# A change to a kernel

A Trainium2 kernel in Tile for eight cores. Each change is traced through the code before it is run; then its result is given, and at the end why.

## The inputs

From the reference program:

~~~python
kernel_name = 'mk_xattn_seq_d1_seqx_r4_fa4a87'
_drawn_inputs = setup_float32
def setup_float32(seed: int=0):
    np.random.seed(seed)
    _w = jnp.asarray
    def _rec_inputs():
        import jax
        import jax.numpy as jnp
        _rk = jax.random.key(0)
        x = -0.000125 + 0.9999 * jax.random.normal(jax.random.fold_in(_rk, 1), (16, 128, 1024), jnp.float32)
        _lenS = 128 - jax.random.randint(jax.random.fold_in(_rk, 7), (16,), 0, max(1, 128 // 4) + 1, jnp.int32)
        _lenS2 = 128 - jax.random.randint(jax.random.fold_in(_rk, 8), (16,), 0, max(1, 128 // 4) + 1, jnp.int32)
        _ctx_4096P = jax.random.normal(jax.random.fold_in(_rk, 11), (16, 16, 1024), jnp.float32)
        _ctx_4096c = jax.random.dirichlet(jax.random.fold_in(_rk, 511), 0.3 * jnp.ones((16,), jnp.float32), (16, 128))
        _ctx_4096t = jnp.einsum('bsk,bkd->bsd', _ctx_4096c, _ctx_4096P)
        _ctx_4096t = _ctx_4096t * jax.lax.rsqrt(jnp.mean(jnp.square(_ctx_4096t)) + 1e-12) * 0.953939
        ctx_4096 = -1.52775e-05 + 0.999936 * (_ctx_4096t + 0.3 * jax.random.normal(jax.random.fold_in(_rk, 611), (16, 128, 1024), jnp.float32))
        return (x, ctx_4096)
    x, ctx_4096 = _rec_inputs()
    def _L0_xattn_setup():
        import jax, jax.numpy as jnp
        import numpy as np
        B, C, N, H = (16, 128, 1024, 8)
        key = jax.random.key(0)
        ks = jax.random.split(key, 10)
        s = 0.02
        return {'rgb_emb': jax.random.normal(ks[0], (B, C, N), jnp.float32), 'geo_emb': jax.random.normal(ks[1], (B, C, N), jnp.float32), 'wq_rgb': jax.random.normal(ks[2], (C, C), jnp.float32) * s, 'wk_rgb': jax.random.normal(ks[3], (C, C), jnp.float32) * s, 'wv_rgb': jax.random.normal(ks[4], (C, C), jnp.float32) * s, 'wq_point': jax.random.normal(ks[5], (C, C), jnp.float32) * s, 'wk_point': jax.random.normal(ks[6], (C, C), jnp.float32) * s, 'wv_point': jax.random.normal(ks[7], (C, C), jnp.float32) * s, 'proj_r2p': jax.random.normal(ks[8], (C, C), jnp.float32) * s, 'proj_p2r': jax.random.normal(ks[9], (C, C), jnp.float32) * s}
    _L0_xattn_all = _L0_xattn_setup()
    _L0_xattn_in = {k: v for k, v in _L0_xattn_all.items() if k in ('wq_rgb', 'wk_rgb', 'wv_rgb', 'wq_point', 'wk_point', 'wv_point', 'proj_r2p', 'proj_p2r')}
    del _L0_xattn_all
    return {'x': x, 'ctx_4096': ctx_4096, 'L0_xattn_wq_rgb': _L0_xattn_in['wq_rgb'], 'L0_xattn_wk_rgb': _L0_xattn_in['wk_rgb'], 'L0_xattn_wv_rgb': _L0_xattn_in['wv_rgb'], 'L0_xattn_wq_point': _L0_xattn_in['wq_point'], 'L0_xattn_wk_point': _L0_xattn_in['wk_point'], 'L0_xattn_wv_point': _L0_xattn_in['wv_point'], 'L0_xattn_proj_r2p': _L0_xattn_in['proj_r2p'], 'L0_xattn_proj_p2r': _L0_xattn_in['proj_p2r']}
def setup_float32(seed=0):
    import zlib
    import numpy as np
    out = dict(_drawn_inputs(seed))
    spreads = {}
    factors = {'L0_xattn_wq_rgb': 8.0,
     'L0_xattn_wk_rgb': 8.0,
     'L0_xattn_wv_rgb': 5.733,
     'L0_xattn_wq_point': 8.0,
     'L0_xattn_wk_point': 8.0,
     'L0_xattn_wv_point': 6.041,
     'L0_xattn_proj_r2p': 5.559,
     'L0_xattn_proj_p2r': 5.836}
    for name, (base, spread) in spreads.items():
        noise = np.random.default_rng([zlib.crc32(name.encode()), seed]).standard_normal(out[name].shape)
        drawn = base * np.exp(spread * noise) if base else spread * noise
        out[name] = jnp.asarray(drawn.astype(out[name].dtype))
    for name, factor in factors.items():
        out[name] = (out[name] * factor).astype(out[name].dtype)
    return out
def setup_inputs():
    return {k: jnp.asarray(v).astype(jnp.bfloat16) for k, v in setup_float32(0).items()}
~~~

## The kernel

This version passes the check below.

~~~python
import itertools
import concourse.bass as bass
import concourse.tile as tile
from concourse import mybir
from concourse.libnrt import PhysicalAddress, TRN2_NUM_CORES_PER_NODE
from concourse.replica_groups import get_dma_mask_from_physical, logical_to_physical_core_id
BF = mybir.dt.bfloat16
F32 = mybir.dt.float32
ACTF = mybir.ActivationFunctionType
ALU = mybir.AluOpType
AX = mybir.AxisListType
ENG = mybir.EngineType
C, N, D = 128, 1024, 16
NB = 2
HALF = 512
BIG = -(2.0 ** 100)
def input_shard_spec():
    return {
        "x": (("core_a", "core_b", "hbm"), None, None),
        "ctx_4096": (("core_a", "core_b", "hbm"), None, None),
    }
def kernel(tc, ins, outs):
    nc = tc.nc
    x, g, out = ins["x"], ins["ctx_4096"], outs[0]
    W = {k[len("L0_xattn_"):]: v for k, v in ins.items() if k.startswith("L0_xattn_")}
    sl = [slice(0, HALF), slice(HALF, N)]
    quads = [slice(32 * q, 32 * q + 32) for q in range(4)]
    with (
        tc.sbuf_pool(name="const", bufs=1) as cp,
        tc.sbuf_pool(name="data", bufs=1) as dp,
        tc.psum_pool(name="bank", bufs=1) as pp,
    ):
        recv = [[dp.tile([C, N], BF, name=f"recv{r}_{b}") for b in range(NB)] for r in range(1, 8)]
        flat_recv = [t for row in recv for t in row]
        xs = [dp.tile([C, N], BF, name=f"x{b}") for b in range(NB)]
        gs = [dp.tile([C, N], BF, name=f"g{b}") for b in range(NB)]
        ot = [[dp.tile([C, HALF], BF, name=f"o{b}_{h}") for h in range(2)] for b in range(NB)]
        wt = {k: cp.tile([C, C], BF, name=f"n_{k}") for k in
              ("wq_rgb", "wk_rgb", "wk_point", "wq_point", "proj_p2r", "proj_r2p", "wv_point", "wv_rgb")}
        ident = cp.tile([C, C], BF, name="ident")
        mask = cp.tile([C, 2 * D], BF, name="mask")
        mfull = cp.tile([C, C], BF, name="mfull")
        junk = cp.tile([C, HALF], BF, name="junk")
        QK = [cp.tile([C, C], BF, name=f"QK{i}") for i in range(2)]
        KQ = cp.tile([C, 2, C], BF, name="KQ")
        PT = cp.tile([C, 2, C], BF, name="PT")
        sums = ((0, 0), (0, 1), (1, 0))
        xg = {bh: cp.tile([C, HALF], BF, name=f"xg{bh[0]}{bh[1]}") for bh in sums}
        VT = cp.tile([C, 2, C], BF, name="VT")
        groups = [
            [(1, 0, 0)], [(2, 0, 0)], [(1, 0, 1)], [(4, 0, 0)], [(5, 0, 0), (6, 0, 0)], [(3, 0, 0), (4, 0, 1)],
            [(5, 0, 1), (7, 0, 0), (2, 0, 1)], [(3, 0, 1)], [(6, 0, 1)], [(7, 0, 1)],
            [(1, 1, 0)], [(2, 1, 0), (4, 1, 0), (1, 1, 1)], [(5, 1, 0), (6, 1, 0), (3, 1, 0)],
            [(4, 1, 1), (5, 1, 1), (7, 1, 0)], [(2, 1, 1), (3, 1, 1)], [(6, 1, 1)], [(7, 1, 1)],
        ]
        sem_of = {p: i for i, gr in enumerate(groups) for p in gr}
        uid = itertools.count()
        def bank(i, shape, dt=F32):
            return pp.tile(shape, dt, name=f"bank{next(uid)}", offset=i * 2048)
        def dcopy(dst, src):
            nc.vector.tensor_copy(dst, src)
        def acopy(dst, src):
            nc.scalar.copy(dst, src)
        class Batch:
            def __init__(self, b):
                self.b = b
                t = lambda shape, nm, dt=BF: dp.tile(shape, dt, name=f"{nm}_{b}")
                self.xT = [t([C, 4, C], f"xT{h}") for h in range(2)]
                self.gT = ([t([C, 4, C], f"gT{h}") for h in range(2)] if b else
                           [t([C, 4, 4, 32], f"gT{h}") for h in range(2)])
                self.M = t([C, C], "M")
                self.T = [t([C, C], f"T{i}") for i in range(2)]
                self.nm = [t([C, 1], f"nm{i}", F32) for i in range(2)]
                self.ssum = [t([C, 1], f"ss{i}", F32) for i in range(2)]
                self.rs = [t([C, 1], f"rs{i}", F32) for i in range(2)]
                self.A = [t([C, 2 * D], f"A{i}") for i in range(2)]
                self.At = [t([C, 2 * D], f"At{i}") for i in range(2)]
                self.B = [t([C, C], f"B{i}") for i in range(2)]
                self.V = [[t([C, HALF], f"V{i}{h}") for h in range(2)] for i in range(2)]
                self.po, self.po_bank, self.pc, self.addend = {}, {}, {}, {}
            def tr(self, which, lo, n, bk):
                src = (xs, gs)[which][self.b]
                p = bank(bk, [C, n, C], BF)
                for k in range(n):
                    nc.tensor.transpose(p[:, k, :], src[:, (lo + k) * C:(lo + k + 1) * C], ident[:])
                return p
            def tr_rows(self, which, lo, rows, bks, pre=0):
                src = (xs, gs)[which][self.b]
                nt = C // rows // len(bks)
                ps = [bank(bk, [C, nt, 2 * HALF], BF) for bk in bks]
                for k in range(-pre, 4):
                    for r in range(C // rows):
                        rs = slice(rows * r, rows * r + rows)
                        d, t = ((512, junk[rs, 0:C]) if k < 0 else
                                (k * rows, src[rs, (lo + k) * C:(lo + k + 1) * C]))
                        nc.tensor.transpose(ps[r // nt][:, r % nt, d:d + rows], t, ident[rs, rs])
                return [p[:, :, 0:4 * rows].rearrange("p r (k q) -> p k r q", q=rows) for p in ps]
            def mm_M(self, pms, lo, n):
                for p, cs in zip(pms, (slice(0, 80), slice(80, C))):
                    for k in range(lo, lo + n):
                        nc.tensor.matmul(p[:], lhsT=self.xT[k // 4][:, k % 4, :], rhs=self.gT[k // 4][:, k % 4, cs],
                                         start=(k == 0), stop=(k == 7))
            def mm_M2(self, pms, lo, n):
                for p, qs in zip(pms, (slice(0, 3), slice(3, 4))):
                    for k in range(lo, lo + n):
                        nc.tensor.matmul(p[:], lhsT=self.xT[k // 4][:, k % 4, :], rhs=self.gT[k // 4][:, qs, k % 4, :],
                                         start=(k == 0), stop=(k == 7))
            def mm_T(self, i, bk):
                p = bank(bk, [C, C])
                nc.tensor.matmul(p[:], lhsT=self.M[:], rhs=QK[i][:], start=True, stop=True)
                return p
            def mm_mask(self, bk):
                p = bank(bk, [C, 2 * D])
                nc.tensor.matmul(p[:], lhsT=ident[:], rhs=mask[:], start=True, stop=False)
                return p
            def mm_S(self, i, p, masked=True):
                for q in quads:
                    if not masked:
                        nc.tensor.matmul(p[q, :], lhsT=ident[:, q], rhs=mask[:], start=True, stop=False)
                    l, r = (self.T[0][:, q], KQ[:, 0, q]) if i == 0 else (KQ[:, 1, q], self.T[1][:, q])
                    nc.tensor.matmul(p[q, :], lhsT=l, rhs=r, start=False, stop=True)
            def rmax(self, i, p):
                nc.vector.tensor_reduce(out=self.nm[i][:], in_=p[:], axis=AX.X, op=ALU.max, negate=True)
            def exp(self, i, p):
                nc.scalar.activation(out=self.A[i][:], in_=p[:], func=ACTF.Exp, bias=self.nm[i][:],
                                     accum_out=self.ssum[i][:])
            def tA(self, i):
                nc.vector.transpose(self.At[i][:], self.A[i][:])
            def recip(self, i):
                nc.vector.reciprocal(self.rs[i][:], self.ssum[i][:])
            def mm_B(self, i, bk):
                p = bank(bk, [C, C])
                for q in quads:
                    nc.tensor.matmul(p[q, :], lhsT=self.At[i][q, :], rhs=PT[q, i, :], start=True, stop=True)
                return p
            def evB(self, i, p):
                if i == 0:
                    nc.vector.tensor_scalar_mul(self.B[0][:], p[:], self.rs[0][:])
                else:
                    nc.scalar.activation(out=self.B[1][:], in_=p[:], func=ACTF.Copy, scale=self.rs[1][:])
            def mm_V(self, i, h, bk, part=None, into=None):
                r_ = (part if isinstance(part, slice) else
                      slice(0, HALF) if part is None else slice(part * 256, part * 256 + 256))
                s_ = slice(h * HALF + r_.start, h * HALF + r_.stop)
                p = bank(bk, [C, s_.stop - s_.start]) if into is None else into
                dst = p[:] if into is None else p[:, r_]
                nc.tensor.matmul(dst, lhsT=VT[:, i, :], rhs=(gs, xs)[i][self.b][:, s_], start=True, stop=True)
                return p
            def evV(self, eng, i, h, p, part=None):
                s_ = (part if isinstance(part, slice) else
                      slice(0, HALF) if part is None else slice(part * 256, part * 256 + 256))
                eng(self.V[i][h][:, s_], p[:, s_] if p.shape[-1] == HALF else p[:])
            def piece(self, name, h, c0, c1, bk):
                self.pc[name] = (h, slice(c0, c1))
                self.po_bank[name] = bk
            def resid(self, name, bare_x=False):
                h, cs = self.pc[name]
                w = cs.stop - cs.start
                full = slice(h * HALF + cs.start, h * HALF + cs.stop)
                self.po[name] = bank(self.po_bank[name], [C, w])
                if (self.b, h) in sums:
                    srcs = (xg[self.b, h][:, cs],)
                elif bare_x:
                    srcs, self.addend[name] = (gs[self.b][:, full],), xs[self.b][:, full]
                else:
                    srcs = (xs[self.b][:, full], gs[self.b][:, full])
                for i, src in enumerate(srcs):
                    nc.tensor.matmul(self.po[name][:], lhsT=ident[:], rhs=src, start=(i == 0), stop=False)
            def mm_out(self, names, order=(0, 1)):
                for i in order:
                    for name in names:
                        h, cs = self.pc[name]
                        first = name not in self.po
                        if first:
                            self.po[name] = bank(self.po_bank[name], [C, cs.stop - cs.start])
                            self.addend[name] = xg[self.b, h][:, cs]
                        nc.tensor.matmul(self.po[name][:], lhsT=self.B[i][:], rhs=self.V[i][h][:, cs],
                                         start=first, stop=(i == order[1]))
            def ev_out(self, eng, name):
                h, cs = self.pc[name]
                if name in self.addend:
                    nc.vector.tensor_tensor(out=ot[self.b][h][:, cs], in0=self.po[name][:], in1=self.addend[name],
                                            op=ALU.add)
                else:
                    eng(ot[self.b][h][:, cs], self.po[name][:])
        def wtr(names, bk):
            p = bank(bk, [C, len(names), C], BF)
            for i, k in enumerate(names):
                nc.tensor.transpose(p[:, i, :], wt[k][:], ident[:])
            return p
        def fill(n, cols=256):
            for _ in range(n):
                nc.tensor.matmul(pj[:, 0:cols], lhsT=junk[:, 0:C], rhs=junk[:, 0:cols], start=True, stop=True)
        with tc.manual_schedule(engines={ENG.PE, ENG.DVE, ENG.Activation, ENG.SP, ENG.Pool}):
            nc.sync.dma_start(out=xs[0][:, sl[0]], in_=x[0, :, sl[0]])
            nc.sync.dma_start(out=gs[0][:, sl[0]], in_=g[0, :, sl[0]])
            nc.sync.dma_start(out=xs[0][:, sl[1]], in_=x[0, :, sl[1]])
            nc.sync.dma_start(out=gs[0][:, sl[1]], in_=g[0, :, sl[1]])
            for k in ("wq_rgb", "wk_rgb", "wk_point", "wq_point", "proj_p2r"):
                nc.sync.dma_start(out=wt[k][:], in_=W[k][:, :])
            nc.sync.dma_start(out=xs[1][:], in_=x[1, :, :])
            nc.sync.dma_start(out=gs[1][:], in_=g[1, :, :])
            nc.scalar.preload_act_table(ACTF.Exp)
            nc.vector.memset(junk[:], 0.0)
            nc.vector.memset(ident[:], 0.0)
            nc.vector.memset(mfull[:], 0.0)
            nc.gpsimd.affine_select(out=ident[:], in_=ident[:], compare_op=ALU.not_equal, fill=1.0, base=0,
                                    pattern=[[-1, C]], channel_multiplier=1)
            m4 = mfull[:].rearrange("p (a b) -> p a b", b=D)
            nc.gpsimd.affine_select(out=m4, in_=m4, compare_op=ALU.is_ge, fill=BIG, base=0,
                                    pattern=[[-D, 8], [0, D]], channel_multiplier=1)
            nc.gpsimd.affine_select(out=m4, in_=m4, compare_op=ALU.is_ge, fill=BIG, base=D - 1,
                                    pattern=[[D, 8], [0, D]], channel_multiplier=-1)
            for k in ("wv_rgb", "wv_point", "proj_r2p"):
                nc.gpsimd.dma_start(out=wt[k][:], in_=W[k][:, :])
            def add_residuals(b, h):
                nc.gpsimd.tensor_tensor(out=xg[b, h][:], in0=xs[b][:, sl[h]], in1=gs[b][:, sl[h]], op=ALU.add)
            add_residuals(0, 0)
            add_residuals(0, 1)
            with tc.collective(replica_groups=[list(range(8))], shared_outs=[t[:] for t in flat_recv], sems=len(groups)) as cc:
                add_residuals(1, 0)
                pj = bank(6, [C, HALF])
                fill(3, 512)
                fill(1, 384)
                for q in quads:
                    nc.vector.tensor_copy(mask[q, :], mfull[q, q])
                a = Batch(0)
                for p in ((0, 0, 0, 114, 0), (1, 0, 114, 396, 3), (5, 0, 396, 512, 1), (2, 1, 0, 288, 7), (3, 1, 288, 416, 4), (4, 1, 416, 512, 6)):
                    a.piece(*p)
                def rows_of(t, n):
                    return t.rearrange("p k (r q) -> p k r q", r=n)
                (p,) = a.tr_rows(0, 0, 64, (0,))
                dcopy(rows_of(a.xT[0][:], 2), p)
                p, p_ = a.tr_rows(1, 0, 64, (2, 3), 3)
                dcopy(a.gT[0][:, 0:2], p[:, :, 0].rearrange("p k (n q) -> p n k q", q=32))
                acopy(a.gT[0][:, 2:4], p_[:, :, 0].rearrange("p k (n q) -> p n k q", q=32))
                (p,) = a.tr_rows(0, 4, 64, (4,), 3)
                dcopy(rows_of(a.xT[1][:], 2), p)
                p, p_ = a.tr_rows(1, 4, 32, (0, 6), 3)
                acopy(a.gT[1][:, 0:2], p.rearrange("p k r q -> p r k q"))
                dcopy(a.gT[1][:, 2:4], p_.rearrange("p k r q -> p r k q"))
                pms = [bank(2, [C, 96]), bank(4, [C, 32])]
                pqk0 = wtr(("wq_rgb",), 3)
                dcopy(QK[0][:], pqk0[:, 0, :])
                a.mm_M2(pms, 0, 4)
                a.mm_M2(pms, 4, 4)
                dcopy(a.M[:, 0:96], pms[0][:])
                acopy(a.M[:, 96:C], pms[1][:])
                pqk1 = wtr(("wk_rgb",), 0)
                dcopy(QK[1][:], pqk1[:, 0, :])
                pv1 = wtr(("wv_rgb",), 5)
                acopy(VT[:, 1, :], pv1[:, 0, :])
                pv0 = wtr(("wv_point",), 1)
                dcopy(VT[:, 0, :], pv0[:, 0, :])
                pkq = wtr(("wk_point", "wq_point"), 6)
                nc.vector.tensor_scalar_mul(KQ[:, 0], pkq[:, 0, :], 0.25)
                s0 = a.mm_mask(7)
                ppt = bank(3, [C, 2, C], BF)
                nc.tensor.transpose(ppt[:, 1, :], wt["proj_r2p"][:], ident[:])
                t0 = [bank(2, [C, 80]), bank(4, [C, 48])]
                for p, cs in zip(t0, (slice(0, 80), slice(80, C))):
                    nc.tensor.matmul(p[:], lhsT=a.M[:], rhs=QK[0][:, cs], start=True, stop=True)
                nc.tensor.transpose(ppt[:, 0, :], wt["proj_p2r"][:], ident[:])
                t1 = a.mm_T(1, 0)
                va, vb = slice(0, 368), slice(368, HALF)
                v10a = a.mm_V(1, 0, 5, va)
                acopy(a.T[0][:, 0:80], t0[0][:])
                dcopy(a.T[0][:, 80:C], t0[1][:])
                acopy(a.T[1][:], t1[:])
                nc.vector.tensor_scalar_mul(KQ[:, 1], pkq[:, 1, :], 0.25)
                dcopy(PT[:], ppt[:])
                a.mm_S(0, s0)
                s1 = bank(2, [C, 2 * D])
                a.mm_S(1, s1, False)
                a.evV(acopy, 1, 0, v10a, va)
                a.rmax(0, s0)
                a.rmax(1, s1)
                v10b = a.mm_V(1, 0, 4, vb)
                a.evV(dcopy, 1, 0, v10b, vb)
                v00 = a.mm_V(0, 0, 1)
                v11 = a.mm_V(1, 1, 6)
                v01 = bank(5, [C, HALF])
                a.mm_V(0, 1, 5, 0, v01)
                a.exp(0, s0)
                a.exp(1, s1)
                a.tA(0)
                a.recip(0)
                a.tA(1)
                a.recip(1)
                b0 = a.mm_B(0, 7)
                b1 = a.mm_B(1, 2)
                a.mm_V(0, 1, 5, 1, v01)
                a.resid(1)
                a.resid(3)
                a.evV(acopy, 0, 0, v00)
                a.evB(0, b0)
                a.evB(1, b1)
                for j in (slice(0, 288), slice(288, HALF)):
                    a.evV(dcopy, 1, 1, v11, j)
                    a.evV(acopy, 0, 1, v01, j)
                a.mm_out((0, 1, 5))
                a.mm_out((2,), (1, 0))
                a.mm_out((3,), (1, 0))
                a.resid(4)
                a.mm_out((4,), (1, 0))
                c = Batch(1)
                for p in ((0, 0, 0, 124, 0), (1, 0, 124, 388, 1), (5, 0, 388, 512, 6), (2, 1, 0, 256, 4), (3, 1, 256, 512, 5)):
                    c.piece(*p)
                px0 = [c.tr(0, 2 * j, 2, (2, 5)[j]) for j in range(2)]
                pg0 = [c.tr(1, 2 * j, 2, (0, 1)[j]) for j in range(2)]
                px1 = [c.tr(0, 4 + 2 * j, 2, (3, 7)[j]) for j in range(2)]
                pg1 = [c.tr(1, 4 + lo, n, bk) for lo, n, bk in ((0, 2, 6), (2, 1, 2), (3, 1, 0))]
                a.ev_out(dcopy, 0)
                a.ev_out(acopy, 1)
                a.ev_out(dcopy, 5)
                a.ev_out(dcopy, 2)
                a.ev_out(acopy, 3)
                a.ev_out(acopy, 4)
                dcopy(c.xT[0][:, 0:2, :], px0[0][:])
                acopy(c.xT[0][:, 2:4, :], px0[1][:])
                dcopy(c.gT[0][:, 0:2, :], pg0[0][:])
                acopy(c.gT[0][:, 2:4, :], pg0[1][:])
                dcopy(c.xT[1][:, 0:2, :], px1[0][:])
                acopy(c.xT[1][:, 2:4, :], px1[1][:])
                dcopy(c.gT[1][:, 0:2, :], pg1[0][:])
                dcopy(c.gT[1][:, 2:3, :], pg1[1][:])
                acopy(c.gT[1][:, 3:4, :], pg1[2][:])
                v10 = bank(4, [C, HALF])
                c.mm_V(1, 0, 4, 0, v10)
                c.evV(acopy, 1, 0, v10, 0)
                pms = [bank(5, [C, 80]), bank(1, [C, 48])]
                for lo in (0, 4, 6, 7):
                    c.mm_M(pms, lo, {0: 4, 4: 2}.get(lo, 1))
                acopy(c.M[:, 0:80], pms[0][:])
                dcopy(c.M[:, 80:C], pms[1][:])
                c.mm_V(1, 0, 4, 1, v10)
                c.evV(acopy, 1, 0, v10, 1)
                v00 = c.mm_V(0, 0, 6)
                c.evV(dcopy, 0, 0, v00)
                s0 = c.mm_mask(3)
                s1 = c.mm_mask(7)
                t0 = c.mm_T(0, 0)
                t1 = c.mm_T(1, 1)
                v11 = c.mm_V(1, 1, 5)
                acopy(c.T[0][:], t0[:])
                acopy(c.T[1][:], t1[:])
                c.mm_S(0, s0)
                c.mm_S(1, s1)
                v01a = c.mm_V(0, 1, 2, 0)
                c.evV(acopy, 1, 1, v11, 0)
                c.rmax(0, s0)
                c.rmax(1, s1)
                c.resid(2, True)
                v01b = c.mm_V(0, 1, 6, 1)
                c.resid(1)
                c.exp(0, s0)
                c.exp(1, s1)
                c.tA(0)
                c.recip(0)
                c.tA(1)
                c.recip(1)
                c.evV(acopy, 1, 1, v11, 1)
                c.evV(acopy, 0, 1, v01b, 1)
                b0 = c.mm_B(0, 3)
                b1 = c.mm_B(1, 7)
                c.resid(3)
                c.evB(0, b0)
                c.evV(dcopy, 0, 1, v01a, 0)
                c.evB(1, b1)
                c.mm_out((0, 1, 5))
                c.mm_out((2, 3))
                c.ev_out(dcopy, 0)
                c.ev_out(acopy, 1)
                c.ev_out(dcopy, 5)
                c.ev_out(dcopy, 2)
                c.ev_out(acopy, 3)
                for arm in tc.SwitchCoreId([ENG.Pool, ENG.SP], n=TRN2_NUM_CORES_PER_NODE):
                    cc.wait_entry_barrier(synchronizes=[])
                    rank = arm.logical % 8
                    base = arm.logical - rank
                    tgt = PhysicalAddress.from_phys(logical_to_physical_core_id(base, arm.node_id_4, trn_type="TRN2"))
                    if rank == 0:
                        waited = set()
                        def wait(r, b, h):
                            i = sem_of[(r, b, h)]
                            if i in waited:
                                return
                            waited.add(i)
                            n = 0
                            for r_, b_, h_ in groups[i]:
                                src = logical_to_physical_core_id(base + r_, arm.node_id_4, trn_type="TRN2")
                                n += get_dma_mask_from_physical(src, tgt.phys).bit_count()
                            cc.wait_inc(cc.sems[i], n,
                                        acquire=[recv[r_ - 1][b_][:, sl[h_]] for r_, b_, h_ in groups[i]])
                        def store(eng, r, b, h):
                            if r:
                                wait(r, b, h)
                            src = recv[r - 1][b][:, sl[h]] if r else ot[b][h][:]
                            eng.dma_start(out=out[r * NB + b, :, sl[h]], in_=src)
                        sp, pl = nc.sync, nc.gpsimd
                        for eng, r, b, h in (
                            (sp, 0, 0, 0), (sp, 0, 0, 1), (sp, 1, 0, 0), (sp, 2, 0, 0), (pl, 1, 0, 1), (sp, 4, 0, 0),
                            (pl, 5, 0, 0), (pl, 6, 0, 0), (sp, 3, 0, 0), (pl, 4, 0, 1), (sp, 5, 0, 1), (pl, 7, 0, 0),
                            (sp, 2, 0, 1), (sp, 3, 0, 1), (sp, 6, 0, 1), (sp, 0, 1, 0),
                            (pl, 7, 0, 1), (sp, 0, 1, 1), (sp, 1, 1, 0), (sp, 2, 1, 0), (pl, 4, 1, 0), (sp, 1, 1, 1),
                            (sp, 5, 1, 0), (pl, 6, 1, 0), (sp, 3, 1, 0), (pl, 4, 1, 1), (sp, 5, 1, 1), (pl, 7, 1, 0),
                            (pl, 2, 1, 1), (sp, 3, 1, 1), (sp, 6, 1, 1), (sp, 7, 1, 1),
                        ):
                            store(eng, r, b, h)
                    else:
                        mask_e = get_dma_mask_from_physical(arm.pa.phys, tgt.phys)
                        for b in range(NB):
                            for h in range(2):
                                cc.remote_dma(recv[rank - 1][b][:, sl[h]], ot[b][h][:],
                                              remote_sem=cc.sems[sem_of[(rank, b, h)]],
                                              pid=tgt.pnc, routing_id=tgt.rid, dma_engine_mask=mask_e)
            nc.sync.keepalive_nop([nc.sync.lower_ap(t[:]) for t in flat_recv])
            nc.sync.clobber_nop([nc.sync.lower_ap(t[:]) for row in ot for t in row])
~~~

## The check

Each version is built for the chip and then run in the instruction-level simulator with its race detector on. The run must end, and the outputs must be finite and agree with the reference within bounds. A version can fail by a data race, a semaphore race, a deadlock, NaN or inf, wrong values, a read of memory that it has not written, or a refusal by the build. The simulator fills memory that was never written with NaN and refuses most reads of bytes that still belong to an earlier tile. Tile gives a tile its slot at its first write; tiles of one tag take their slots in the order in which the code first writes them, while other ready work may be reordered; a deadlock over slots is found when the kernel is built. The race detector takes semaphore waits and drains, with what follows from them, as order. Queue order serves between TensorE's matmuls and transposes, except in the row-tile case below; on another engine it does not order a compute instruction's write after an earlier compute instruction's read, whatever the distance. It also counts as data races, when nothing orders them, two engines on one PSUM bank and 32-partition quadrant, reads included; two matmuls from different row tiles of one tiling mode into one bank and quadrant; and two Pool instructions in which different Q7 cores both read or both write the same 16 partitions, the cores being counted from each operand's start partition. A wait on an engine's compute instruction covers its earlier compute instructions. Most reads of SBUF or PSUM bytes last written under another tensor's name are refused, padding included.

## Change 1, to the kernel above

~~~diff
--- before.py
+++ after.py
@@ -293,10 +293,11 @@
                 a.resid(1)
                 a.resid(3)
                 a.evV(acopy, 0, 0, v00)
+                a.evV(dcopy, 1, 1, v11, slice(0, 36))
                 a.evB(0, b0)
                 a.evB(1, b1)
                 for j in (slice(0, 288), slice(288, HALF)):
-                    a.evV(dcopy, 1, 1, v11, j)
+                    a.evV(dcopy, 1, 1, v11, slice(max(j.start, 36), j.stop))
                     a.evV(acopy, 0, 1, v01, j)
                 a.mm_out((0, 1, 5))
                 a.mm_out((2,), (1, 0))
~~~

### Trace

1. The diff has two edits in batch 0's tail. First, `a.evV(dcopy, 1, 1, v11, slice(0, 36))` is inserted between `a.evV(acopy, 0, 0, v00)` and `a.evB(0, b0)`: VectorE, PSUM bank 6 (`v11 = a.mm_V(1, 1, 6)`), destination `V[1][1]` of batch 0, columns 0 to 35. Second, the loop's dcopy slice becomes `slice(max(j.start, 36), j.stop)`. No semaphore, tag or shape of a tile changes.

2. Column cover. Trip 1: j = 0..288, dcopy takes max(0, 36) = 36 to 288. Trip 2: j = 288..512, max(288, 36) = 288 to 512. With 0..36 first, the union is 0..512, with no gap and no overlap. The acopy of v01 keeps j itself: 0..288 and 288..512.

3. Does `evV` accept the slice? `s_ = (part if isinstance(part, slice) else ...)` takes it as it stands. `p[:, s_] if p.shape[-1] == HALF else p[:]`: v11 is made by `mm_V` with part None, so `s_.stop - s_.start` is 512 and its last dim is HALF. The source is then `p[:, 0:36]`, and the destination `self.V[1][1][:, 0:36]`; shapes are [128, 36] both. `slice` and `max` are Python builtins; the local name `sl` does not shadow them. The `s_` and `vb` names stay untouched.

4. Operand legality. VectorE reads fp32 PSUM and writes bf16 SBUF. The start at column 36 is 144 bytes in PSUM, a multiple of 4, and 72 bytes in SBUF, a multiple of 2. The Trainium skill's SBUF page asks only for a start at a multiple of the element size, so both hold. There is no bf16 write into PSUM.

5. Is bank 6 written before the earlier read? `v11 = a.mm_V(1, 1, 6)` stands in the text before `a.exp(0, s0)`, and writes all 512 columns with start and stop set. Its operands are `VT[:, 1, :]`, written by `acopy(VT[:, 1, :], pv1[:, 0, :])`, and xs[0]. The new copy follows in program order, and Tile tracks the read after write from the tile's accesses, so VectorE gets the wait for the PE instruction.

6. Could another engine hold bank 6 at that time? Earlier users are pkq (read by the two `tensor_scalar_mul` into KQ on VectorE, both in the text before v11's matmul), gT's p_ and pj. The next user is `a.piece` 4 at bank 6, first written at `a.resid(4)`, after the loop's reads. Its release depends on all accessors of v11, the added one included; the last dcopy of v11 still comes after the added one on VectorE, and a wait on it covers earlier ones. ScalarE does not read v11: acopy in the loop reads v01 in bank 5, and `a.evV(acopy, 0, 0, v00)` reads bank 1. So the bank has no second engine in that span.

7. Does moving VectorE work ahead of `evB(0, b0)` build a cycle? In the manual schedule VectorE then runs recip(1), copy 0..36, evB(0), copy 36..288, copy 288..512. The added copy waits only for v11's matmul, which precedes `mm_B` on the PE and depends on nothing from VectorE after recip(1). On the PE, `mm_B(0, 7)` needs At[0] from tA(0), before the copy. `a.resid(1)` into bank 3 and `a.resid(3)` into bank 4 wait for earlier evacuations (ppt, v10b) already issued. No wait points backward.

8. Write to `V[1][1]`: is there an earlier reader whose order matters? `V` is allocated per Batch, under names like `V11_0`; batch 1 has `V11_1`. The only readers are `mm_out((2,), (1, 0))`, (3,) and (4,), all later in the text. Piece 2 reads 0..288, now written by two VectorE copies rather than one; piece 3 reads 288..416 and piece 4 416..512, from one copy. The PE wait for the second copy of piece 2's range covers the first, as the check allows for a wait on an engine's instruction.

9. The three VectorE writes touch disjoint columns, so no write follows another at the same bytes, and the reads of bank 6 by one engine do not conflict. evB(0) writes B[0] from bank 7 with rs[0]; its reciprocal is no longer its near neighbour. The recip(0) output is still ordered by Tile's tracked dependency, and tA(1), recip(1) and the new copy stand between.

10. Values: the copies are the same elements rounded the same way, so the output is bit for bit what it was. The riskiest new access is the read of v11 in bank 6 before evB; the tracked write by `v11 = a.mm_V(1, 1, 6)` ahead of it in the text closes it, and `a.resid(4)` stays after the last reader. A pass is forecast.

Verdict before the run: it passes the check (chance of passing: 96 in 100).

### Result

The version passed the check.

## Why change 1 passed

A near version read memory that it had not written, or went out of bounds:

~~~text
concourse.bass_interp.WorkerFailure: Worker process crashed during simulation: 1 (exit code 1), 2 (exit code 1), 3 (exit code 1), 4 (exit code 1), 5 (exit code 1), 6 (exit code 1), 7 (exit code 1), 8 (exit code 1)
Worker 1 raised RuntimeError: Attempt to read data for sbuf tensor V01_0_209 (id: 68) accessed memory that's partially uninitialized
(The other workers' errors are in this exception's `raised`, and on stderr.)
~~~

From that version to this one:

~~~diff
--- before.py
+++ after.py
@@ -297,6 +297,6 @@
                 a.evB(0, b0)
                 a.evB(1, b1)
-                for j in (slice(36, 288), slice(288, HALF)):
-                    a.evV(dcopy, 1, 1, v11, j)
+                for j in (slice(0, 288), slice(288, HALF)):
+                    a.evV(dcopy, 1, 1, v11, slice(max(j.start, 36), j.stop))
                     a.evV(acopy, 0, 1, v01, j)
                 a.mm_out((0, 1, 5))
~~~

The easiest place to break was the loop that splits v11. Its `j` serves two copies: `a.evV(dcopy, 1, 1, v11, ...)`, whose first 36 columns now come from the added copy before `evB(0, b0)`, and `a.evV(acopy, 0, 1, v01, j)`, which still has to fill all 512 columns of `V[0][1]`.

The line that keeps it right is `for j in (slice(0, 288), slice(288, HALF))`, left whole, with the clip applied only inside the dcopy: `slice(max(j.start, 36), j.stop)`. V[1][1] is then written as 0..36, 36..288 and 288..512, and V[0][1] as 0..288 and 288..512.

The near version moved the clip into the loop header, `slice(36, 288)`. V[1][1] was still complete, but the acopy of v01 then wrote only 36..512. Columns 0 to 35 of V[0][1] had no writer, while `a.mm_out((2,), (1, 0))` reads 0..288 of it with i = 0. The message names `V01_0_209`, the name that Batch 0 gives `V[0][1]`, as partially uninitialized. The reading instruction is not named; it is likely that matmul of piece 2. The deciding rule, that a version can fail by a read of memory that it has not written, is the check's; the column counts come from the code.

On a chip. No chip run of this version is shown, and a pass in the simulator leaves that open.

The trace in hindsight. The forecast was right. Step 2 decided it: it recounted the dcopy's three ranges and noted that "The acopy of v01 keeps j itself: 0..288 and 288..512", which is exactly what the near version lost. Step 8 covered the readers of V[1][1] only and step 10 named bank 6 as the riskiest access, so the shared loop variable was closed in step 2 but not singled out as the danger. The result settles, for the simulator, the doubts of steps 6 and 7 on bank 6 and on a cycle.

To carry over. When a loop's slice feeds several copies and one copy's range is trimmed, recount the written columns of every tile that the slice feeds against what its later matmuls read.
